# A change to a kernel

A Trainium2 kernel in Tile. Each change is traced through the code before it is run; then its result is given, and at the end why.

## The inputs

From the reference program:

~~~python
kernel_name = 'mk_metaformer_d1_conv_nchw256_00edd8'
~~~

The reference program's inputs, by name, type and shape:

~~~text
x: float32 [4, 256, 32, 32]
L0_conv_norm_w: float32 [256]
L0_conv_norm_b: float32 [256]
L0_conv_skip_scale: float32 [1]
L0_conv_m_inw: float32 [4, 256, 64]
L0_conv_m_convw: float32 [4, 128, 4]
L0_conv_m_convb: float32 [4, 128]
L0_conv_m_xpw: float32 [4, 36, 128]
L0_conv_m_dtw: float32 [4, 128, 4]
L0_conv_m_dtb: float32 [4, 128]
L0_conv_m_alog: float32 [4, 128, 16]
L0_conv_m_d: float32 [4, 128]
L0_conv_m_outw: float32 [4, 64, 128]
L0_conv_qdw_w: float32 [4, 64, 3]
L0_conv_qdw_b: float32 [4]
L0_conv_qpw_w: float32 [4, 4, 1]
L0_conv_qpw_b: float32 [4]
L0_conv_rdw_w: float32 [256, 1, 3]
L0_conv_rdw_b: float32 [256]
L0_conv_rpw_w: float32 [256, 256, 1]
L0_conv_rpw_b: float32 [256]
L0_conv_fdw_w: float32 [512, 1, 3]
L0_conv_fdw_b: float32 [512]
L0_conv_fpw_w: float32 [256, 512, 1]
L0_conv_fpw_b: float32 [256]
L0_conv_lc_w: float32 [256, 1, 3]
L0_conv_lc_b: float32 [256]
L0_conv_attn_inw: float32 [768, 256]
L0_conv_attn_inb: float32 [768]
L0_conv_attn_outw: float32 [256, 256]
L0_conv_attn_outb: float32 [256]
L0_conv_lgn_w: float32 [256]
L0_conv_lgn_b: float32 [256]
L0_conv_fc_w: float32 [256, 512]
L0_conv_fc_b: float32 [256]
L0_conv_dwc_w: float32 [256, 1, 3, 3]
L0_conv_dwc_b: float32 [256]
L0_conv_proj_w: float32 [256, 256]
L0_conv_proj_b: float32 [256]
L0_ffn_Wg: float32 [256, 8]
L0_ffn_bg: float32 [8]
L0_ffn_W1: float32 [8, 256, 1024]
L0_ffn_b1: float32 [8, 1024]
L0_ffn_W2: float32 [8, 1024, 256]
L0_ffn_b2: float32 [8, 256]
~~~

## The kernel

This version passes the check below. Parts that the changes do not touch are left out, as marked.

~~~python
from contextlib import ExitStack
import concourse.bass as bass
import concourse.tile as tile
from concourse import mybir
from concourse.bass import ds, ts
from concourse.masks import make_identity
from concourse._compat import with_exitstack
F32 = mybir.dt.float32
AF = mybir.ActivationFunctionType
ALU = mybir.AluOpType
AX = mybir.AxisListType
P = 128
C = 256
NC2 = C // P
HH = WW = 32
N = HH * WW
HALF = 512
NB, DM, DIN, DS, DTR, KC = 4, 64, 128, 16, 4, 4
NHEAD, HD = 8, 32
NE, DFF = 8, 1024
NHC = DFF // P
LEFT = KC - 1
_VECS = [
# ... lines 24 to 29 left out
_AT = {}
# ... lines 31 to 34 left out
NCOL = _ncol
SPAN, INVERSE, ADDED = 1e18, 1e12, 1e-19
LATE, LATEST = 4, 3
LOG_EXP = "natural_log_exp_and_others"
@with_exitstack
def kernel_body(ctx: ExitStack, tc: tile.TileContext, *args):
    nc = tc.nc
    B = args[0].shape[0]
    fpool = ctx.enter_context(tc.tile_pool(name="flag", bufs=1))
    sums = fpool.tile([P, 2, B * 4], F32, name="sums")
    bad = fpool.tile([1, 1], mybir.dt.int32, name="bad")
    network(tc, *args, sums=sums, bad=bad)
    again = nc.values_load(
        bad[0:1, 0:1], min_val=0, max_val=1, skip_runtime_bounds_check_because="0 or 1"
    )
    with tc.If(again > 0):
        network(tc, *args)
# ... lines 52 to 79 left out
):
    nc = tc.nc
    shifted = sums is None
    B = x.shape[0]
    cpool = ctx.enter_context(tc.tile_pool(name="consts", bufs=1))
    psum = ctx.enter_context(tc.tile_pool(name="psum", bufs=8, space=bass.MemoryType.PSUM))
    def ps_tile(name):
        return psum.tile([P, HALF], F32, tag="ps", name=name)
    dram = ctx.enter_context(tc.tile_pool(name="x1_dram", bufs=1, space=bass.MemoryType.DRAM))
    XL = [dram.tile([P, NC2, N], F32, name=f"XL_{b}") for b in range(B)]
    V = cpool.tile([P, NCOL], F32, name="V")
    nc.scalar.dma_start(V, vecs)
    def col(name, i=0, rows=slice(0, P)):
        at = _AT[name] + i
        return V[rows, at : at + 1]
    ident = cpool.tile([P, P], F32, name="ident")
    make_identity(nc, ident)
    ones_mean = cpool.tile([P, P], F32, name="ones_mean")
    nc.gpsimd.memset(ones_mean, 1.0 / C)
    eps6 = cpool.tile([P, 1], F32, name="eps6")
    nc.gpsimd.memset(eps6, 1e-6)
    eps5 = cpool.tile([P, 1], F32, name="eps5")
    nc.gpsimd.memset(eps5, 1e-5)
    eps11 = cpool.tile([P, 1], F32, name="eps11")
    nc.gpsimd.memset(eps11, 1e-11)
    added = cpool.tile([P, 1], F32, name="added")
    nc.gpsimd.memset(added, ADDED)
    one = cpool.tile([P, 1], F32, name="one")
# ... lines 108 to 112 left out
    with tc.tile_pool(name="w_conv", bufs=1) as wp, tc.tile_pool(
        name="act8", bufs=8
    ) as act8, tc.tile_pool(name="act4", bufs=7) as act4, tc.tile_pool(
        name="act2", bufs=17
    ) as act2, tc.tile_pool(name="steps", bufs=2) as actd, tc.tile_pool(
        name="steps4", bufs=6
    ) as acts, tc.tile_pool(name="rows", bufs=3) as actc, tc.tile_pool(
        name="small", bufs=1
    ) as small, tc.tile_pool(
        name="spread", bufs=2, space=bass.MemoryType.DRAM
    ) as spread:
        XN = {}
        def place_xn(b):
            xn = XN[b] = act8.tile([P, NC2, N + LEFT], F32, tag="a8", name=f"xn_{b}")
            nc.gpsimd.memset(xn[:, :, 0:LEFT], 0.0)
            for c in range(NC2):
                nc.sync.dma_start(xn[:, c, LEFT:], x[b, ts(c, P), :])
        place_xn(0)
        later = []
        def load(ap, name, eng=None):
            t = wp.tile(list(ap.shape), F32, name=name)
            if eng is None:
                later.append((t, ap))
            else:
                eng.dma_start(t, ap)
            return t
# ... lines 139 to 144 left out
        qdwT_s = wp.tile([P, NC2 * 3 * NB + 32 - NB], F32, name="qdwT_s")
        qpwT_s = wp.tile([P, C], F32, name="qpwT_s")
        qdw_b = wp.tile([P, 1], F32, name="qdw_b")
# ... lines 148 to 150 left out
        wqkT_s = wp.tile([P, NC2, 4, P], F32, name="wqkT_s")
        qk_b = wp.tile([P, 4], F32, name="qk_b")
        vb = wp.tile([P, NC2], F32, name="vb")
        ob = wp.tile([P, NC2], F32, name="ob")
        prb = wp.tile([P, NC2], F32, name="prb")
        fcm = wp.tile([P, 2 * NC2, 1], F32, name="fcm")
        fcb = wp.tile([P, NC2], F32, name="fcb")
# ... lines 158 to 232 left out
        GD, GS = DIN // 32, DS // 4
        states = [ts(i, 32) for i in range(4)]
        quads = wp.tile([P, 32], F32, name="quads")
        nc.vector.tensor_reduce(quads, ident.rearrange("p (s g) -> p g s", s=4), AX.X, ALU.add)
        A = wp.tile([P, GD, NB, GS], F32, name="A")
        inwk = wp.tile([P, NC2, KC, DIN], F32, name="inwk")
        wdt = wp.tile([P, NB, DIN], F32, name="wdt")
        al = act4.tile([P, GD, NB * DS], F32, tag="a4", name="al")
# ... lines 241 to 243 left out
        dtw_s = act4.tile([DTR, NB, DIN], F32, tag="a4", name="dtw_s")
        nc.scalar.dma_start(dtw_s, dtwT)
        def weights():
            for n in range(NB):
# ... lines 248 to 254 left out
                )
                taps = ps(f"taps_{n}")
                nc.tensor.matmul(
                    taps, ones, diag.rearrange("p k d -> p (k d)"), start=True, stop=True
# ... lines 259 to 266 left out
            for n in range(NB):
                xp = ps(f"xpw_{n}")
                nc.tensor.transpose(xp[0:DTR, 0:P], xpwT_s[:, n, 0:DTR], ident)
                xpw = a2(f"xpw_s_{n}", DTR)
                nc.scalar.copy(xpw[:, 0:P], xp[0:DTR, 0:P])
                yield 1
                wd = ps(f"wd_{n}")
                nc.tensor.matmul(wd[:, 0:P], xpw[:, 0:P], dtw_s[:, n, :], start=True, stop=True)
                nc.scalar.copy(wdt[:, n, :], wd[:, 0:P])
# ... lines 276 to 285 left out
        def ps(name):
            return psum.tile([P, HALF], F32, tag="ps", name=name)
        def a8(name):
            return act8.tile([P, NC2, N], F32, tag="a8", name=name)
        def a8_padded(name):
            t = act8.tile([P, NC2, N + 2], F32, tag="a8", name=name)
            nc.gpsimd.memset(t[:, :, 0:1], 0.0)
            nc.gpsimd.memset(t[:, :, N + 1 : N + 2], 0.0)
            return t
        def a4(name):
            return act4.tile([P, N], F32, tag="a4", name=name)
        def a2(name, rows=P):
            return act2.tile([rows, HALF], F32, tag="a2", name=name)
        def half(h):
            return ts(h, HALF)
        loaded = [None]
        def log_exp():
            if loaded[0] != LOG_EXP:
                nc.scalar.preload_act_table_set(LOG_EXP)
                loaded[0] = LOG_EXP
        def root(r, var, eps, scale=1.0):
            log_exp()
            nc.scalar.activation(r, var, AF.Ln, bias=eps, scale=scale)
            nc.scalar.activation(r, r, AF.Exp, scale=-0.5)
        def product(name, w, co, chunks):
            out = ps(name)
            for ci, chunk in enumerate(chunks):
                nc.tensor.matmul(
                    out, w[:, ci, ts(co, P)], chunk, start=(ci == 0), stop=(ci == len(chunks) - 1)
                )
            return out
        def column_mean(name, chunks):
            out = ps(name)
            for ci, chunk in enumerate(chunks):
                nc.tensor.matmul(
                    out, ones_mean, chunk, start=(ci == 0), stop=(ci == len(chunks) - 1)
                )
            return out
        def in_turn(items, make, use, lag=2, every=1):
            made, lag = [], lag // every
            for at in range(len(items) + lag):
                if at >= lag:
                    use(items[at - lag], made[at - lag])
                if at < len(items):
                    made.append(make(items[at]))
                yield every
        CO_H = [(co, h) for co in range(NC2) for h in range(2)]
        def depthwise3(dst, c, src, c_src, w, wi, bias):
            nc.scalar.activation(
                dst[:, c, :], src[:, c_src, 0:N], AF.Identity, bias=bias, scale=col(w, 3 * wi)
            )
            yield 1
            for k in (1, 2):
                nc.vector.scalar_tensor_tensor(
                    dst[:, c, :], src[:, c_src, k : k + N], col(w, 3 * wi + k), dst[:, c, :],
                    ALU.mult, ALU.add,
                )
                yield 1
        def edge(d):
            return slice(max(0, -d), HH - max(0, d)), slice(max(0, d), HH - max(0, -d))
        XM = {}
        def first_normalised():
            xn = XN[0]
            def part(c, h):
                return xn[:, c, ds(LEFT + h * HALF, HALF)]
# ... lines 351 to 377 left out
            def part(c, h):
                return xn[:, c, ds(LEFT + h * HALF, HALF)]
            yield 4
            def centre(h, mean):
                for c in range(NC2):
                    nc.vector.tensor_tensor(part(c, h), part(c, h), mean, ALU.subtract)
# ... lines 384 to 411 left out
        T = {}
        LEAD = 3
        NSTEP = GS * GD
        def where(n):
            return n // 2, slice((n % 2) * DM, (n % 2) * DM + DM)
        def project_u(b, n, h):
            c, rows = where(n)
            up = T[b, n, h, "up"] = ps(f"up_{b}_{n}_{h}")
            for k in range(KC):
                nc.tensor.matmul(
                    up, inwk[rows, c, k, :], XN[b][rows, c, ds(k + h * HALF, HALF)],
                    start=(k == 0), stop=(k == KC - 1),
                )
        def project_z(b, n, h):
            c, rows = where(n)
            zp = T[b, n, h, "zp"] = ps(f"zp_{b}_{n}_{h}")
            nc.tensor.matmul(
                zp, inwT_s[rows, c, ts(1, DIN)], XN[b][rows, c, ds(LEFT + h * HALF, HALF)],
                start=True, stop=True,
            )
        def copy_z(b, n, h):
            if h == 0:
                T[b, n, "z"] = a4(f"z_{b}_{n}")
            nc.scalar.copy(T[b, n, "z"][:, half(h)], T[b, n, h, "zp"])
        def silu(b, n):
            u = T[b, n, "u"] = a4(f"u_{b}_{n}")
            for h in range(2):
                nc.scalar.activation(
                    u[:, half(h)], T[b, n, h, "up"], AF.Silu, bias=col("convb", n)
                )
            for at in T.pop("z", []) + [(b, n, "z")]:
                nc.scalar.activation(T[at], T[at], AF.Silu)
            loaded[0] = None
            log_exp()
        def project_dt(b, n, h):
            dtp = T[b, n, h, "dtp"] = ps(f"dtp_{b}_{n}_{h}")
            nc.tensor.matmul(
                dtp, wdt[:, n, :], T[b, n, "u"][:, half(h)], start=True, stop=True
            )
        def softplus(b, n, h):
            dtp = T[b, n, h, "dtp"]
            low = T[b, n, h, "low"] = a2(f"low_{b}_{n}_{h}")
            over = T[b, n, h, "over"] = a2(f"over_{b}_{n}_{h}")
            nc.scalar.activation(low, dtp, AF.Abs, bias=col("dtb", n))
            nc.scalar.activation(over, dtp, AF.Relu, bias=col("dtb", n))
            nc.scalar.activation(low, low, AF.Exp, scale=-1.0)
            nc.scalar.activation(low, low, AF.Ln, bias=one)
        def sum_dt(b, n, h, eng=nc.gpsimd):
            both = T[b, n, h, "dt"] = actd.tile([P, 2, HALF], F32, tag="dt", name=f"dt_{b}_{n}_{h}")
            eng.tensor_tensor(both[:, 0, :], T[b, n, h, "low"], T[b, n, h, "over"], ALU.add)
        def times_u(b, n, h, eng=nc.gpsimd):
            both = T[b, n, h, "dt"]
            eng.tensor_tensor(
                both[:, 1, :], both[:, 0, :], T[b, n, "u"][:, half(h)], ALU.mult
            )
        def spread_dt(b, n, h, g):
            t = T[b, n, h, "dts", g] = acts.tile(
                [P, 2, HALF], F32, tag="dts", name=f"dts_{b}_{n}_{h}_{g}"
            )
            for r in states:
                nc.sync.dma_start(t[r], T[b, n, h, "dt"][ts(g, 32)])
        def project_c(b, n, h):
            cp = T[b, n, h, "cp"] = ps(f"cp_{b}_{n}_{h}")
            nc.tensor.matmul(
                cp[0:DS], xpwT_s[:, n, DTR + DS :], T[b, n, "u"][:, half(h)], start=True, stop=True
            )
        def copy_c(b, n, h):
            c_rows = a2(f"c_{b}_{n}_{h}", DS)
            nc.scalar.copy(c_rows, T[b, n, h, "cp"][0:DS])
            cd = T[b, n, h, "cd"] = spread.tile([DS, HALF], F32, tag="cd", name=f"cd_{b}_{n}_{h}")
            nc.sync.dma_start(cd, c_rows)
        def spread_c(b, n, h, q):
            t = T[b, n, h, "cs", q] = actc.tile([P, HALF], F32, tag="cs", name=f"cs_{b}_{n}_{h}_{q}")
            for i, r in enumerate(states):
                s = 4 * q + i
                nc.sync.dma_start(t[r], T[b, n, h, "cd"][s : s + 1, :].to_broadcast([32, HALF]))
        def spread_b(b, n, h, q):
            bs = T[b, n, h, "bs", q] = ps(f"bs_{b}_{n}_{h}_{q}")
            for i, r in enumerate(states):
                s = DTR + 4 * q + i
                nc.tensor.matmul(
                    bs[r], xpwT_s[:, n, s : s + 1].to_broadcast([P, 32]),
                    T[b, n, "u"][:, half(h)], start=True, stop=True,
                )
        def decay(b, n, h, i):
            q, g = divmod(i, GD)
            dA = T[b, n, h, "dA", i] = a2(f"dA_{b}_{n}_{h}_{i}")
            nc.scalar.activation(
                dA, T[b, n, h, "dts", g][:, 0, :], AF.Exp, scale=A[:, g, n, q : q + 1]
            )
        def step(b, n, h, i):
            q, g = divmod(i, GD)
            dBu = ps(f"dBu_{b}_{n}_{h}_{i}")
            nc.vector.tensor_tensor(
                dBu, T[b, n, h, "dts", g][:, 1, :], T[b, n, h, "bs", q], ALU.mult
            )
            hs = T[b, n, h, "hs", i] = a2(f"hs_{b}_{n}_{h}_{i}")
            if h == 0 and i == 0:
                T[b, n, "last"] = small.tile([P, NSTEP], F32, tag="last", name=f"last_{b}_{n}", bufs=2)
            last = T[b, n, "last"][:, i : i + 1]
            nc.vector.tensor_tensor_scan(
                hs, T[b, n, h, "dA", i], dBu, 0.0 if h == 0 else last, ALU.mult, ALU.add
            )
            if h == 0:
                nc.gpsimd.tensor_copy(last, hs[:, HALF - 1 : HALF])
            nc.gpsimd.tensor_tensor(hs, hs, T[b, n, h, "cs", q], ALU.mult)
        def sums_of(b, n, h, q):
            if q == 0:
                T[b, n, h, "yp"] = ps(f"yp_{b}_{n}_{h}")
            for g in range(GD):
                nc.tensor.matmul(
                    T[b, n, h, "yp"][ts(g, 32)], quads, T[b, n, h, "hs", q * GD + g],
                    start=(q == 0), stop=(q == GS - 1),
                )
        def gather(b, n, h):
            y = T[b, n, h, "y"] = a2(f"y_{b}_{n}_{h}")
            nc.vector.scalar_tensor_tensor(
                y, T[b, n, "u"][:, half(h)], col("dskip", n), T[b, n, h, "yp"], ALU.mult, ALU.add
            )
            nc.gpsimd.tensor_tensor(y, y, T[b, n, "z"][:, half(h)], ALU.mult)
        def project_out(b, n, h):
            _, rows = where(n)
            op = T[b, n, h, "op"] = ps(f"op_{b}_{n}_{h}")
            nc.tensor.matmul(op[rows], moutT_s[:, n, :], T[b, n, h, "y"], start=True, stop=True)
        def add_skip(b, n, h):
            c, rows = where(n)
            if n == 0 and h == 0:
                XM[b] = a8_padded(f"xm_{b}")
            nc.vector.scalar_tensor_tensor(
                XM[b][rows, c, ds(1 + h * HALF, HALF)], XN[b][rows, c, ds(LEFT + h * HALF, HALF)],
                col("skip", 0, rows), T[b, n, h, "op"][rows], ALU.mult, ALU.add,
            )
        before = {
            1: [(sums_of, GS - 1)], 3: [(gather,)], 6: [(project_out,)], 8: [(add_skip,)],
        }
        behind = {
            0: [(project_dt,)], 2: [(softplus,)], 4: [(sum_dt,)], 5: [(times_u,)],
            10: [(spread_dt, 0)], 11: [(spread_dt, 1)], 13: [(spread_b, 0), (spread_dt, 2), (spread_c, 0)],
            14: [(spread_dt, 3)],
        }
        group = [
            {
                3: [(project_z, 0)], 5: [(copy_z, 0)], 6: [(project_z, 1)], 8: [(copy_z, 1)],
                9: [(project_u, 0)], 10: [(project_u, 1)], 12: [(silu,)],
            },
            {3: [(project_c, 0)], 5: [(copy_c, 0)], 7: [(project_c, 1)], 9: [(copy_c, 1)]},
        ]
        parts = [(b, n, h) for b in range(B) for n in range(NB) for h in range(2)]
        def first_part():
            u = T[0, 0, "u"] = a4("u_0_0")
            for h in range(2):
# ... lines 563 to 568 left out
                if h == 0:
# ... lines 570 to 572 left out
                    times_u(0, 0, 0, nc.vector)
                    for g in range(GD):
                        spread_dt(0, 0, 0, g)
            for h in range(2):
                project_c(0, 0, h)
                copy_c(0, 0, h)
            spread_c(0, 0, 0, 0)
            spread_b(0, 0, 0, 0)
            for h in range(2):
                project_z(0, 0, h)
                copy_z(0, 0, h)
            T["z"] = [(0, 0, "z")]
            for i in range(LEAD):
                decay(0, 0, 0, i)
        def scan(at, i, stop):
            b, n, h = parts[at]
            q, g = divmod(i, GD)
            if at > 0:
                for what, *args in before.get(i, ()):
                    if parts[at - 1] not in finished:
                        what(*parts[at - 1], *args)
            if at + 1 < len(parts):
                for what, *args in behind.get(i, ()):
                    if what is not spread_b or not stop:
                        what(*parts[at + 1], *args)
            nb, nn = (b, n + 1) if n + 1 < NB else (b + 1, 0)
            if nb < B:
                for what, *args in group[h].get(i, ()):
                    what(nb, nn, *args)
            if g == 1 and q + 1 < GS:
                spread_b(b, n, h, q + 1)
            if g == 0 and q + 1 < GS:
                spread_c(b, n, h, q + 1)
            if g == 1 and q > 0:
                sums_of(b, n, h, q - 1)
            ahead = i + LEAD
            if ahead < NSTEP:
                decay(b, n, h, ahead)
            elif at + 1 < len(parts) and not stop:
                decay(*parts[at + 1], ahead - NSTEP)
            step(b, n, h, i)
        finished = set()
        def finish_part(at):
            part = parts[at]
            finished.add(part)
            sums_of(*part, GS - 1)
            yield 1
            gather(*part)
            yield 2
            project_out(*part)
            yield 1
            add_skip(*part)
            yield 1
        def resume(at):
            spread_b(*parts[at], 0)
            for i in range(LEAD):
                decay(*parts[at], i)
        XM2 = {}
        def convolutions(b):
            xl = XM2[b] = a8_padded(f"xl_{b}")
            nc.sync.dma_start(xl[:, :, 1 : N + 1], XL[b])
            yield 4
            d = [a8(f"d4_{b}_{i}") for i in range(2)]
            for c in range(NC2):
                yield from depthwise3(d[0], c, xl, c, "fdw_w", c, col("fdw_b", c))
            while not T.get(("whole", b)):
                yield 1
            xm = XM.pop(b)
            qd, qs = ps(f"qd_{b}"), a2(f"qs_{b}")
            for k in range(3):
                for i in range(4):
                    h, c = divmod(i, 2)
                    nc.tensor.matmul(
                        qd[ts(i, 32)], qdwT_s[:, ds((3 * c + k) * NB, 32)],
                        xm[:, c, ds(k + h * HALF, HALF)],
                        start=(k == 0), stop=(k == 2),
                    )
                yield 1 if k else 0
            yield 1
            nc.scalar.activation(qs, qd, AF.Identity, bias=qdw_b)
            yield 1
            def gate(c):
                gp = []
                for h in range(2):
                    gp.append(ps(f"gp_{b}_{c}_{h}"))
                    r = ts(h, 64)
                    nc.tensor.matmul(
                        gp[h], qpwT_s[r, ts(c, P)], qs[r], start=True, stop=True
                    )
                return gp
            gs = []
            def sigmoid(c, gp):
                gs.append(a4(f"g_{b}_{c}"))
                for h in range(2):
                    nc.scalar.activation(
                        gs[c][:, half(h)], gp[h], AF.Sigmoid, bias=col("qpw_b", c)
                    )
                loaded[0] = None
                log_exp()
# ... lines 672 to 679 left out
            def residual(at, r):
                co, h = at
                inner = xm[:, co, ds(1 + h * HALF, HALF)]
                nc.vector.scalar_tensor_tensor(inner, r, col("rpw_b", co), inner, ALU.add, ALU.add)
# ... lines 684 to 699 left out
            def mixed(at, r):
                co, h = at
                inner = xl[:, co, ds(1 + h * HALF, HALF)]
                nc.vector.scalar_tensor_tensor(inner, r, col("fpw_b", co), inner, ALU.add, ALU.add)
            yield from in_turn(
                CO_H, lambda at: product(
                    f"fp_{b}_{at[0]}_{at[1]}", fpwT_s, at[0],
                    [d[ci // 2][:, ci % 2, half(at[1])] for ci in range(4)],
                ), mixed, lag=2 if b == B - 1 else 4, every=1 if b == B - 1 else 2,
            )
            yield from prepared(b)
        def largest(b, g, q, k):
            each = small.tile([P, 4, N // P, 2], F32, tag="each", name=f"each_{b}_{g}")
            for i in range(4):
                r = ts(i, HD)
                for qt in range(N // P):
                    for h in range(2):
                        sp = ps(f"sp_{b}_{g}_{i}_{qt}_{h}")
                        nc.tensor.matmul(
                            sp, q[r, ts(qt, P)], k[r, half(h)], start=True, stop=True
# ... lines 720 to 723 left out
            mneg = small.tile([P, 4 * N // P, 1], F32, tag="mneg", name=f"mneg_{b}_{g}")
            nc.vector.tensor_reduce(
                mneg, each.rearrange("p i t h -> p (i t) h"), AX.X, ALU.min
            )
            tp = ps(f"mT_{b}_{g}")
            nc.tensor.transpose(tp[0 : 4 * N // P, 0:P], mneg.rearrange("p i a -> p (i a)"), ident)
            mT = small.tile([4 * N // P, P], F32, tag="mT", name=f"mT_{b}_{g}")
# ... lines 731 to 738 left out
        OT, XLOC, QKV = {}, {}, {}
        NK = N // P
        def prepared(b):
            xm2 = XM2[b]
            v8 = a8(f"v8_{b}").rearrange("p c (t x) -> p (c t) x", x=C)
            def values(t2):
                vp = ps(f"vp_{b}_{t2}")
                for t in range(2):
                    for ci in range(NC2):
                        nc.tensor.matmul(
                            vp[:, ts(t, C)], xm2[:, ci, ds(1 + (2 * t2 + t) * P, P)],
                            wvT_s[:, ci, :], start=(ci == 0), stop=(ci == NC2 - 1),
                        )
                return vp
# ... lines 753 to 772 left out
        def attention(b):
            v8, qk = QKV.pop(b)
            rows = [
                largest(b, g, qk[g][:, 0, :], qk[g][:, 1, :]) if shifted else None
                for g in range(2)
            ]
            yield 1
            steps = [(g, h, kt) for g in range(2) for h in range(2) for kt in range(NK)]
            def logits(g, h, kt):
                q, k = qk[g][:, 0, :], qk[g][:, 1, :]
                sts = [ps(f"st_{b}_{g}_{h}_{kt}_{i}") for i in range(4)]
                for i in range(4):
                    r = ts(i, HD)
                    nc.tensor.matmul(
                        sts[i], k[r, ts(kt, P)], q[r, half(h)], start=True, stop=not shifted
                    )
                    if shifted:
# ... lines 790 to 800 left out
            def sum_pair():
                kt, acc, es = pairs.pop()
                for i in range(4):
                    nc.tensor.matmul(
                        acc[ts(i, HD)], ones[:, 0:HD], es[i], start=(kt == 1), stop=(kt == NK - 1)
                    )
            def end_block(g, h, values, total):
                low, out = a2(f"low_{b}_{g}_{h}"), OT[b][g][:, half(h)]
                at = (2 * b + g) * 2 + h
                keep = [None, None] if shifted else [sums[:, i, at : at + 1] for i in range(2)]
                nc.scalar.activation(low, total, AF.Copy, accum_out=keep[0])
                nc.scalar.activation(low, low, AF.Ln, bias=added)
                nc.scalar.activation(low, low, AF.Exp, scale=-1.0, accum_out=keep[1])
                nc.vector.tensor_tensor(out, values, low, ALU.mult)
            for at, (g, h, kt) in enumerate(steps):
                es = ahead
                if at + 1 < len(steps):
                    ahead = logits(*steps[at + 1])
                if kt == 0:
                    accs = [ps(f"av_{b}_{g}_{h}_{w}") for w in range(2)]
                for i in range(4):
                    nc.tensor.matmul(
# ... lines 823 to 827 left out
                if kt % 2 == 0:
                    first = es
                else:
                    for i in range(4):
                        nc.vector.tensor_tensor(first[i], first[i], es[i], ALU.add)
                    pairs.append((kt, accs[1], first))
                    if ending:
                        end_block(*ending.pop())
                if kt == NK - 1:
                    ending.append((g, h, *accs))
                if at == len(steps) - 3:
                    T["attended", b] = True
                yield 1
            sum_pair()
            yield 1
            end_block(*ending.pop())
            yield 1
        def local(b):
            yield 3
            XLOC[b] = a8(f"xloc_{b}")
            for c in range(NC2):
                yield from depthwise3(XLOC[b], c, XM2[b], c, "lc_w", c, col("lc_b", c))
            del XM2[b]
        XC = {}
        def pace(b, ticks):
            if b == B - 1:
                T["pace",] = ticks
        def inverse_deviation(name, xc, alone):
            r = a4(f"r_{name}")
            def squares(h):
                sq = [a2(f"sq_{name}_{h}_{c}") for c in range(NC2)]
                for c in range(NC2):
                    nc.scalar.activation(sq[c], xc[:, c, half(h)], AF.Square)
                return sq
            if alone:
# ... lines 863 to 870 left out
                yield 1
            else:
                for h in range(2):
                    sq = squares(h)
# ... lines 875 to 883 left out
        def joined(b):
            xloc, oT = XLOC.pop(b), OT.pop(b)
            pace(b, PACE["product"])
            xglo = a8(f"xglo_{b}")
# ... lines 888 to 899 left out
            yield from in_turn(
# ... lines 901 to 904 left out
                lambda at, r: nc.scalar.activation(
                    xc[:, at[0], half(at[1])], r, AF.Identity, bias=fcb[:, at[0] : at[0] + 1]
                ), lag=3 if b < B - 2 else 2,
            )
            T["joining", b] = True
# ... lines 910 to 918 left out
        def around(b):
            xc = XC.pop(b)
            mv = small.tile([P, NC2, 2], F32, tag="mv", name=f"mv_{b}")
            for c in range(NC2):
                st = small.tile([P, 2, 6], F32, tag="bn", name=f"bn_{b}_{c}", bufs=2)
# ... lines 924 to 927 left out
            rs = small.tile([P, NC2, 2], F32, tag="rs", name=f"rs_{b}")
# ... lines 929 to 937 left out
            for c in range(NC2):
                xz.append(
                    act4.tile([P, HH, WW], F32, tag="a4", name=f"xz_{b}_{c}")
# ... lines 941 to 950 left out
                for k in (0, 1, 2, 3, 5, 6, 7, 8):
                    acc = xi[:, c, :].rearrange("p (i j) -> p i j", j=WW)
                    (to_i, at_i), (to_j, at_j) = (edge(d - 1) for d in divmod(k, 3))
                    nc.vector.scalar_tensor_tensor(
                        acc[:, to_i, to_j], xz[c][:, at_i, at_j], col("dwc_w", 9 * c + k),
                        acc[:, to_i, to_j], ALU.mult, ALU.add,
                    )
                    yield 1 if k % 2 else 0
        def sent_off(b):
            xc = XC.pop(b)
            if b == B - 2:
                yield 6
            def centre(h, mean):
                for c in range(NC2):
                    nc.vector.tensor_tensor(
                        xc[:, c, half(h)], xc[:, c, half(h)], mean, ALU.subtract
                    )
# ... lines 968 to 976 left out
            def residual(at, r):
                co, h = at
                inner = xr[:, co, half(h)]
                nc.vector.scalar_tensor_tensor(
                    inner, r, prb[:, co : co + 1], inner, ALU.add, ALU.add
                )
# ... lines 983 to 989 left out
            for ticks in experts.dispatch(
                b, xr, act8.tile(experts.XR, F32, tag="a8", name=f"XR_{b}"), root,
# ... lines 992 to 998 left out
        def tiles():
            order = [(s, i) for s, n in enumerate(experts.SERIES) for i in range(n)]
            order = order[: len(order) - LATE]
            got, xs, tables = {}, {}, experts.tables
            def temp(name, shape):
                return act2.tile(shape, F32, tag="a2", name=name)
            experts.count_up(0, temp)
            yield 5
            def known(n):
                return experts.counted >= B - 3 + order[n][0]
            def sent(n):
                return T.get(("sent", B - 3 + order[n][0]))
            tables_of = set()
            def table(n):
                tables_of.add(n)
                if order[n][1] == 0:
                    tables.append(experts.series(order[n][0], temp))
            def load(n):
                s, i = order[n]
                if n == 0:
                    w1 = [a8("w1_0")[:, :, 0:DFF]]
                    w2 = [a8("w2_0").rearrange("p c (k x) -> p (c k) x", x=C)]
                else:
                    w = [
                        acts.tile([P, N], F32, tag="dts", name=f"w_{n}_{k}") for k in range(3)
                    ] + [actd.tile([P, N], F32, tag="dt", name=f"w_{n}_3")]
                    w1, w2 = w[0:2], [v.rearrange("p (k c) -> p k c", c=C) for v in w[2:4]]
                b2_s = actc.tile([P, C], F32, tag="cs", name=f"b2_{n}") if n else a2("b2_0")[:, 0:C]
                got[n] = experts.load(s, i, tables[s], w1, w2, b2_s)
            def rows(n):
                s, i = order[n]
                xs[n] = act4.tile([P, 2, experts.ROW], F32, tag="a4", name=f"xs_{n}")
                experts.rows(s, i, tables[s], xs[n])
            def front(n):
                s, i = order[n]
                got[n] += experts.front(
                    n, i, tables[s], xs.pop(n),
                    act4.tile([P, NC2, experts.T], F32, tag="a4", name=f"xT_{n}"),
                )
            def ahead(n, at):
                if n == len(order):
                    return
                if n in got and len(got[n]) > 4:
                    return
                if n in xs and n in got and at >= 5:
                    front(n)
                    return
                if known(n) and n not in tables_of:
                    table(n)
                if n not in xs and sent(n):
                    rows(n)
                if n not in got and known(n):
                    load(n)
            for n in range(len(order)):
                while n not in got or len(got[n]) == 4:
                    ahead(n, NHC)
                    yield 4
                if order[n] in ((0, 2), (1, 2)):
                    experts.count_up(order[n][0] + 1, temp)
                while not T.get(("scanned",)):
                    yield 1
                while T.get(("hold",)):
                    T["held",] = True
                    yield 1
                hs = act8.tile([P, NHC, experts.T], F32, tag="a8", name=f"hs_{n}")
                for at, _ in enumerate(experts.tile(
                    n, got[n], hs, act4.tile([P, 2, C], F32, tag="a4", name=f"ys_{n}")
# ... lines 1066 to 1071 left out
        ALL = {
# ... lines 1073 to 1077 left out
        def start(*what):
            running.extend([tick, w] for w in what)
        def beat():
            nonlocal tick
            tick += 1
            for one_ in list(running):
                while one_[0] <= tick:
                    try:
                        one_[0] += max(next(one_[1]), 0)
                    except StopIteration:
                        running.remove(one_)
                        break
        def drain():
            while running:
                beat()
        def one_by_one(*what):
            for w in what:
                yield from w
        def behind_flag(flag, what):
            while not T.get(flag):
                yield 1
            yield from what
        def flagged(what, *flag):
            yield from what
            T[flag] = True
        def until(*flag):
            while not T.get(flag):
                beat()
        def whole(b):
            T["whole", b] = True
        PARTS = 2 * NB
        PACE = {
            "convolutions": 1.4, "product": 2, "norm": 1.1, "taps": 0.67, "routing": 1.2, "rows": 1
        }
        with tc.manual_schedule(engines=ALL):
# ... lines 1113 to 1116 left out
            for b in range(B):
                for p in range(PARTS):
                    at = b * PARTS + p
                    stop = b > 0 and p == PARTS // 2 - 1 or at == len(parts) - 1
                    if b == 0 and p == 1:
                        start(later_weights())
                    if b == 0 and p == 2:
                        start(normalised(1))
                    if b > 0 and p == 0:
                        start(convolutions(b - 1))
                    if at == len(parts) - 1:
                        start(tiles())
                    for i in range(NSTEP):
                        scan(at, i, stop)
                        if b > 0 and p == 0 and i == 9:
                            whole(b - 1)
                        beat()
                    if b > 0 and p == PARTS // 2 - 1:
                        drain()
                        start(
                            one_by_one(attention(b - 1), joined(b - 1)), finish_part(at),
                            one_by_one(
                                local(b - 1), *([around(b - 2)] if b > 1 else []),
                                *([normalised(b + 1)] if 1 < b < B - 1 else []),
                            ),
# ... lines 1142 to 1166 left out
    if not shifted:
        with tc.tile_pool(name="judge", bufs=1) as jp:
            most = jp.tile([P, 1], F32, name="most")
# ... lines 1170 to 1177 left out
def queue_behind(tc, ins, other):
    tc.add_manual_dep(
        ins.ins, other.ins.name,
        mybir.DependencyInfo(mybir.DependencyClass.NoSync, mybir.DependencyReason.DATA),
        reason="order of one queue",
    )
class Experts:
    T = 256
    SERIES = (8, 8, 23)
    NT = N // P
    ROW = C + 4
    XR = [P, NT, ROW]
    def __init__(self, ctx, tc, psum, B, b1, ident, eps5, ones_mean, Wg, bg, W1, W2, b2, out):
        nc = self.nc = tc.nc
        self.tc, self.psum, self.b1, self.ident, self.eps5 = tc, psum, b1, ident, eps5
        self.W1, self.W2, self.b2, self.out = W1, W2, b2, out
        self.B = B
        T, NT = self.T, self.NT
        NTOK = self.NTOK = B * N
        self.NTILE = NTOK * 2 // T + NE - 1
        PITCH = self.PITCH = NTOK + T
        self.SPARE = NE * PITCH
        md = ctx.enter_context(
            tc.tile_pool(name="moe_dram", bufs=1, space=bass.MemoryType.DRAM)
        )
        self.XS = md.tile([self.SPARE + T, self.ROW], F32, name="XS")
        self.Y = md.tile([NTOK + T, C], F32, name="Y")
        m0 = self.m0 = ctx.enter_context(tc.tile_pool(name="moe0", bufs=1))
        blank = self.blank = m0.tile([P, T // P, self.ROW], F32, name="blank")
# ... lines 1207 to 1215 left out
        Wg_s = m0.tile([P, NC2, NE], F32, name="Wg_s")
        nc.gpsimd.dma_start(Wg_s, Wg)
        bg_s = self.bg_s = m0.tile([P, NE], F32, name="bg_s")
        nc.gpsimd.dma_start(bg_s, bg.partition_broadcast(P))
        gm = psum.tile([P, HALF], F32, tag="ps", name="gm")
# ... lines 1221 to 1224 left out
        Wg_c = self.Wg_c = m0.tile([P, NC2, NE], F32, name="Wg_c")
        for c in range(NC2):
            nc.vector.tensor_tensor(Wg_c[:, c, :], Wg_s[:, c, :], gm[:, 0:NE], ALU.subtract)
        def numbers(name, pattern, base, multiplier=0):
            t = m0.tile([P, NT, NE], F32, name=name)
            nc.gpsimd.iota(
                t, pattern, base=base, channel_multiplier=multiplier,
                allow_small_or_imprecise_dtypes=True,
            )
            return t
        self.num = numbers("num", [[0, NT], [1, NE]], -NE)
        self.region = numbers("region", [[0, NT], [PITCH, NE]], 0)
        self.every = m0.tile([P, P], F32, name="every")
        nc.gpsimd.memset(self.every, 1.0)
        self.before = m0.tile([P, P], F32, name="before")
# ... lines 1240 to 1243 left out
        self.follows = m0.tile([P, NE, NT], F32, name="follows")
        nc.gpsimd.memset(self.follows, 1.0)
        nc.gpsimd.memset(self.follows[:, :, 0:1], 0.0)
        self.count = m0.tile([P, NE, B + 1], F32, name="count")
# ... lines 1248 to 1254 left out
        self.apart = m0.tile([P, 1], F32, name="apart")
        self.blank_rows(self.SPARE)
    def blank_rows(self, at):
        ins = self.nc.scalar.dma_start(
            self.XS[ds(at, self.T), :].rearrange("(n p) c -> p n c", p=P), self.blank
        )
        for other in self.sent + self.read:
            self.tc.declare_no_dep(ins.ins, other.ins, reason="no two share a row")
        self.sent.append(ins)
    def blank_ends(self):
        nc, B = self.nc, self.B
        ends = self.m0.tile([P, NE, 1], mybir.dt.int32, name="ends_i")
# ... lines 1267 to 1285 left out
        at = self.s1(f"at{tagname}")
# ... lines 1287 to 1295 left out
    def all_e(self, a):
        return a.to_broadcast([P, self.NT, NE])
    def s3(self, name):
        return self.m0.tile([P, self.NT, NE], F32, tag=name, name=name)
    def s1(self, name):
        return self.m0.tile([P, self.NT, 1], F32, tag=name, name=name)
    def dispatch(self, b, X1, XR, root, log_exp):
        nc, tc, psum, m0, NT = self.nc, self.tc, self.psum, self.m0, self.NT
        s1, s3, all_e = self.s1, self.s3, self.all_e
        def bank(name):
            return psum.tile([P, HALF], F32, tag="ps", name=name)
        mv = m0.tile([P, NT, 2], F32, tag="mv", name=f"mv_{b}")
        for t2 in range(NT // 2):
# ... lines 1309 to 1319 left out
            for t in (2 * t2, 2 * t2 + 1):
                st = m0.tile([P, 6], F32, tag="st", name=f"st_{b}_{t}", bufs=3)
# ... lines 1322 to 1358 left out
        W = NT * NE
# ... lines 1360 to 1380 left out
        tot = m0.tile([P, NE, NT], F32, tag="tot", name=f"tot_{b}")
        nc.vector.tensor_copy(tot, cp[:, W : 2 * W].rearrange("p (t e) -> p e t", e=NE))
        upto = m0.tile([P, NE, NT], F32, tag="upto", name=f"upto_{b}")
# ... lines 1384 to 1388 left out
        acc = m0.tile([P, NE, NT], F32, tag="acc", name=f"acc_{b}")
# ... lines 1390 to 1403 left out
        to = m0.tile([P, 2, NT], mybir.dt.int32, tag="to", name=f"to_{b}", bufs=2)
# ... lines 1405 to 1426 left out
    def follow(self, ins, others, reason):
        kind = mybir.DependencyInfo(
            mybir.DependencyClass.Sync, mybir.DependencyReason.DATA
        )
        for other in others:
            self.tc.add_manual_dep(ins.ins, other.ins.name, kind, reason=reason)
# ... lines 1433 to 1445 left out
    def tiles_of(self, temp, name, rows, steps):
        nc, K = self.nc, self.NTOK // self.T
        nc.vector.tensor_tensor(steps, rows.to_broadcast([P, NE, K]), steps, ALU.is_gt)
        ntile = temp(f"ntile_{name}", [P, 1, NE])
        nc.vector.tensor_reduce(ntile.rearrange("p a e -> p e a"), steps, AX.X, ALU.add)
        return ntile
    def table(self, temp, keep, name, n, ntile, which, done=None):
# ... lines 1453 to 1459 left out
        S = [P, n, NE]
# ... lines 1461 to 1478 left out
        table = self.m0.tile([P, 2, n], mybir.dt.int32, name=f"table_{name}")
# ... lines 1480 to 1484 left out
    def kept(self, name, shape):
        return self.m0.tile(shape, F32, name=name)
    def series(self, s, temp):
        nc, B, T, n = self.nc, self.B, self.T, self.SERIES[s]
        b = B - len(self.SERIES) + 1 + s
        last = b == B
        before = sum(self.SERIES[:s])
# ... lines 1492 to 1502 left out
        if last:
            self.used = self.m0.tile([P, 1], mybir.dt.int32, name="used")
# ... lines 1505 to 1516 left out
    def run(self, tables):
        tc, nc, n = self.tc, self.nc, self.SERIES[-1]
        s = len(self.SERIES) - 1
        with tc.tile_pool(name="moe2", bufs=2) as m2:
# ... lines 1521 to 1524 left out
            def whole_tile(i):
                j = self.NTILE - n + i
                w1 = m2.tile([P, NC2, DFF], F32, tag="w1", name=f"w1_{j}")
                w2 = m2.tile([P, NHC, C], F32, tag="w2", name=f"w2_{j}")
                got = self.load(
                    s, i, tables[s], [w1], [w2], m2.tile([P, C], F32, tag="b2", name=f"b2_{j}")
                )
                xs = m2.tile([P, 2, self.ROW], F32, tag="xs", name=f"xs_{j}")
                self.rows(s, i, tables[s], xs)
                got += self.front(
                    j, i, tables[s], xs, m2.tile([P, NC2, self.T], F32, tag="xT", name=f"xT_{j}")
                )
                for _ in self.tile(
                    j, got, m2.tile([P, NHC, self.T], F32, tag="hs", name=f"hs_{j}"),
                    m2.tile([P, 2, C], F32, tag="ys", name=f"ys_{j}"),
# ... lines 1540 to 1550 left out
        nc, tc, T = self.nc, self.tc, self.T
# ... lines 1552 to 1566 left out
    def load(self, s, i, table, w1, w2, b2_s):
# ... lines 1568 to 1583 left out
        b1_s = self.m0.tile([P, 1, NHC], F32, tag="b1", name=f"b1_{s}_{i}", bufs=2)
# ... lines 1585 to 1591 left out
    def front(self, j, i, table, xs, xT):
        nc, psum, m0, T = self.nc, self.psum, self.m0, self.T
        expert, _ = table
        xp = psum.tile([P, HALF], F32, tag="ps", name=f"xp_{j}")
# ... lines 1596 to 1599 left out
        late = m0.tile([P, 2, 1], F32, tag="late", name=f"late_{j}", bufs=2)
# ... lines 1601 to 1603 left out
        wgt = m0.tile([P, 2, 1], F32, tag="wgt", name=f"wgt_{j}", bufs=4)
        nc.vector.tensor_tensor(wgt, late, xs[:, :, C + 2 : C + 3], ALU.mult)
        nc.vector.tensor_tensor(wgt, wgt, xs[:, :, C + 1 : C + 2], ALU.add)
        dest = m0.tile([P, 2, 1], mybir.dt.int32, tag="dest", name=f"dest_{j}", bufs=4)
        nc.vector.tensor_copy(dest, xs[:, :, C : C + 1])
        return [xT, wgt, dest]
    def tile(self, j, got, hs, ys):
        nc, psum, T = self.nc, self.psum, self.T
        w1, w2, b2_s, b1_s, xT, wgt, dest = got
        for k2 in range(NHC // 2):
            hp = psum.tile([P, 2, T], F32, tag="ps", name=f"h_{j}_{k2}")
            for i in range(2):
                k = 2 * k2 + i
                for c in range(NC2):
                    nc.tensor.matmul(
                        hp[:, i, :], w1(c, k), xT[:, c, :], start=(c == 0), stop=(c == NC2 - 1)
                    )
            for i in range(2):
                k = 2 * k2 + i
                nc.scalar.activation(hs[:, k, :], hp[:, i, :], AF.Gelu, bias=b1_s[:, 0, k : k + 1])
            yield
        yp = psum.tile([P, HALF], F32, tag="ps", name=f"y_{j}")
        for t in range(2):
            for k in range(NHC):
                nc.tensor.matmul(
                    yp[:, ts(t, C)], hs[:, k, ts(t, P)], w2(k), start=(k == 0), stop=(k == NHC - 1)
                )
                if k % 4 == 3:
                    yield
        nc.vector.tensor_tensor(
            ys, yp[:, 0 : 2 * C].rearrange("p (t c) -> p t c", t=2),
            b2_s.rearrange("p (a c) -> p a c", a=1).to_broadcast([P, 2, C]), ALU.add,
        )
        for t in range(2):
            nc.vector.tensor_scalar(ys[:, t, :], ys[:, t, :], wgt[:, t, :], None, ALU.mult)
        added = []
        for t in range(2):
            if t:
                nc.gpsimd.memset(self.apart, 0.0)
            ins = nc.gpsimd.indirect_dma_start(
                out=self.Y[:, :],
                out_offset=bass.IndirectOffsetOnAxis(ap=dest[:, t, :], axis=0),
                in_=ys[:, t, :], in_offset=None, compute_op=ALU.add,
            )
            for other in added:
                self.tc.declare_no_dep(ins.ins, other.ins, reason="no two share a row")
            self.follow(ins, self.added, "a row may be added to by both")
            added.append(ins)
        self.added = added
    def bring_back(self, b, m2):
        nc, NT = self.nc, self.NT
        y = m2.tile([P, NT, C], F32, tag="yy", name=f"yy_{b}", bufs=self.B)
# ... lines 1656 to 1660 left out
        o = m2.tile([P, NC2, N], F32, tag="o", name=f"o_{b}")
        for h in range(2):
            for c in range(NC2):
                op = self.psum.tile([P, HALF], F32, tag="ps", name=f"op_{b}_{c}_{h}")
# ... lines 1665 to 1679 left out
    def T(w):
        return w.T.reshape(-1, P, w.shape[0]).transpose(1, 0, 2)
    def vec(v):
        return v.reshape(-1, P).T
    def taps(w):
        t = w.reshape(w.shape[0] // P, P, -1)
        return t.transpose(1, 0, 2).reshape(P, -1)
# ... lines 1687 to 1739 left out
def kernel(**inputs):
# ... lines 1741 to 1746 left out
    for name, a in _layout(inputs).items():
        a = _np.ascontiguousarray(a)
        arrays[f"in_{name}_dram"] = a
        args.append(
            nc.dram_tensor(
# ... lines 1752 to 1755 left out
    args.append(nc.dram_tensor("out_0_dram", (shape[0], C, N), F32, kind="ExternalOutput").ap())
# ... lines 1757 to 1761 left out
~~~

## The check

Each version is built for the chip and then run in the instruction-level simulator with its race detector on. The run must end, and the outputs must be finite and agree with the reference within bounds. A version can fail by a data race, a semaphore race, a deadlock, NaN or inf, wrong values, a read of memory that it has not written, or a refusal by the build. The simulator fills memory that was never written with NaN and refuses most reads of bytes that still belong to an earlier tile. Tile gives a tile its slot at its first write; tiles of one tag take their slots in the order in which the code first writes them, while other ready work may be reordered; a deadlock over slots is found when the kernel is built.

## Change 1, to the kernel above

~~~diff
--- before.py
+++ after.py
@@ -499,12 +499,15 @@
             nc.scalar.activation(
                 dA, T[b, n, h, "dts", g][:, 0, :], AF.Exp, scale=A[:, g, n, q : q + 1]
             )
+        def inflow(b, n, h, i):
+            q, g = divmod(i, GD)
+            dBu = T[b, n, h, "dBu", i] = ps(f"dBu_{b}_{n}_{h}_{i}")
+            nc.vector.tensor_tensor(
+                dBu, T[b, n, h, "dts", g][:, 1, :], T[b, n, h, "bs", q], ALU.mult
+            )
         def step(b, n, h, i):
             q, g = divmod(i, GD)
-            dBu = ps(f"dBu_{b}_{n}_{h}_{i}")
-            nc.vector.tensor_tensor(
-                dBu, T[b, n, h, "dts", g][:, 1, :], T[b, n, h, "bs", q], ALU.mult
-            )
+            dBu = T.pop((b, n, h, "dBu", i))
             hs = T[b, n, h, "hs", i] = a2(f"hs_{b}_{n}_{h}_{i}")
             if h == 0 and i == 0:
                 T[b, n, "last"] = small.tile([P, NSTEP], F32, tag="last", name=f"last_{b}_{n}", bufs=2)
@@ -584,6 +587,7 @@
             T["z"] = [(0, 0, "z")]
             for i in range(LEAD):
                 decay(0, 0, 0, i)
+            inflow(0, 0, 0, 0)
         def scan(at, i, stop):
             b, n, h = parts[at]
             q, g = divmod(i, GD)
@@ -610,6 +614,10 @@
                 decay(b, n, h, ahead)
             elif at + 1 < len(parts) and not stop:
                 decay(*parts[at + 1], ahead - NSTEP)
+            if i + 1 < NSTEP:
+                inflow(b, n, h, i + 1)
+            elif at + 1 < len(parts) and not stop:
+                inflow(*parts[at + 1], 0)
             step(b, n, h, i)
         finished = set()
         def finish_part(at):
@@ -627,6 +635,7 @@
             spread_b(*parts[at], 0)
             for i in range(LEAD):
                 decay(*parts[at], i)
+            inflow(*parts[at], 0)
         XM2 = {}
         def convolutions(b):
             xl = XM2[b] = a8_padded(f"xl_{b}")
~~~

### Trace

1. The hunks in order.
 - `inflow` is new. It allocates `dBu` (tag `ps`, one 2 KiB bank), stores it in `T[b, n, h, "dBu", i]`, and does the VectorE multiply.
 - `step` now pops that tile instead of making it.
 - `first_part` adds `inflow(0, 0, 0, 0)`.
 - `scan` adds `inflow` of i+1, or of the next part's 0, before `step`.
 - `resume` adds `inflow(*parts[at], 0)`.

2. Is every key made before its pop? `first_part` makes step 0 of part 0. Trip i=0 makes 1 and pops 0; i=7 makes 8 and pops 7; i=15 makes the next part's 0 and pops 15. With `stop`, i=15 makes nothing and `resume` is the maker. The call to `resume` is left out, but its decays for steps 0 to LEAD-1 were already needed at that place. The keys balance.

3. Are the operands of the earlier multiply written by then? At i=3 it reads `bs` 1, made at i=1 by `if g == 1 and q + 1 < GS`. At i=7 and 11 it reads `bs` 2 and 3, made at i=5 and 9. At i=15 it reads the next part's `bs` 0 (made at 13) and `dts` 0 (made at 10). All come earlier in the code, and Tile carries the waits.

4. Legality: the multiply still has two SBUF/PSUM inputs, only `bs` being in PSUM, and an fp32 output in PSUM. The Trainium skill's PSUM page allows VectorE one tensor input from PSUM, so this stands. The shapes stay [128, 512] fp32, exactly one bank.

5. The pool is `bufs=8`, so live banks matter. Before, a `dBu` lived only inside `step`. Now `dBu` i is live across the preceding beat and the front of trip i, and `dBu` i+1 is first written before the scan reads `dBu` i. Two are live at that point. In exchange, each `bs` dies one trip earlier.

6. Count for an h=0 part, at `inflow`.
 - i=1: previous `yp`, `bs` 0, `bs` 1, `dtp`, two `dBu` = 6.
 - i=6: `op` (6 to 8), second `zp` (6 to 8), `bs` 1, `bs` 2, `yp` (from 5), two `dBu` = 7.
 - i=10: two `up` (read at 12), `bs` 2, `bs` 3, `yp`, two `dBu` = 7.
 - i=15: next `bs` 0, `yp`, two `dBu` = 4.

 The old peak at i=6 and i=10 was 6. An h=1 part peaks at 6 now. Alone, the scan fits in 8.

7. What do the generators hold across a trip? `convolutions` starts at p=0. `yield 4` and six depthwise yields bring it to the beat of i=9, where `whole` is set, so `qd` is held across i=10: 7 + 1 = 8. That is the limit, and it fits.

8. `in_turn` with lag 2 keeps two made items over its yields: `use(items[at - lag], ...)` comes two items after `make`. With `lag=4, every=2`, `4 // 2` is again two. So `fp_` products hold two banks for several ticks, and a default-lag use whose `make` returns one bank holds two. An even part at i=6 or i=10 then needs 7 + 2 = 9 banks, where the old code needed exactly 8.

9. Would such an excess clear itself by another engine freeing a bank? Take i=10. `dBu` 11 waits for a bank on VectorE. `dBu` 10 is freed by scan 10, behind it in the same FIFO; `bs`, `yp` and products finished by `mixed` are also read by later VectorE work. The `up` banks are freed by `silu` on ScalarE at i=12, but ScalarE must first do the decay of step 14 at i=11. Its `dA` has tag `a2`, whose first writes keep code order, so it follows `hs` 10, the output of scan 10. The circle closes: `dBu` 11 waits on `silu`, `silu` on `dA` 14, `dA` 14 on `hs` 10, `hs` 10 on `dBu` 11. At i=6 the circle is the same, with `copy_z` at i=8 behind `dA` 10.

10. Does a two-bank hold meet such a trip? `normalised(1)` starts at p=2 of batch 0, an even part, and the visible `yield 4` puts its means near i=4 to 8; how it calls `in_turn` is left out. `convolutions` runs on past p=1, and `prepared` adds more. The second half of a batch runs `joined`, with lag 2 or 3. Their exact ticks are partly left out, so the meeting is likely rather than proved.

11. Values: the arithmetic is unchanged, and every first write precedes its reads, so races, NaN and wrong values have no source here. What remains is bank supply: one more live PSUM tile in a pool that overlapping work already brings to eight. The forecast is a slot deadlock found when the kernel is built, with a pass possible if no two-bank hold meets i=6 or i=10 of an even part.

Verdict before the run: it deadlocks (chance of passing: 27 in 100).

### Result

The version deadlocked.

~~~text
DeadlockException: Deadlock detected!
Tile dBu_1_1_0_7_2971 (needed by I-2972, InstTensorTensor from kernel.py::505) is waiting for a slot of tag 'ps' of pool 'psum' (bufs=8); all of that tag's slots are held by bs_1_1_0_1_2877, bs_1_1_0_2_2942, dBu_1_1_0_6_2954, fp_0_0_0_2919, fp_0_0_1_2960, op_1_0_1_2965, yp_1_1_0_2947, zp_1_2_1_2967.
Tile dts_1_1_1_2_3084 (needed by I-3085, InstDMACopy from kernel.py::472) is waiting for a slot of tag 'dts' of pool 'steps4' (bufs=6); all of that tag's slots are held by dts_1_1_0_0_2763, dts_1_1_0_1_2778, dts_1_1_0_2_2810, dts_1_1_0_3_2834, dts_1_1_1_0_3034, dts_1_1_1_1_3052.
If the tiles on a line above must be live at the same time, raise bufs= for their tag or give some of them another tag.
  line 1766, in kernel: with _tile.TileContext(nc) as tc:
~~~

## Trying a fix

Step 8 found it: the message's 'ps' line for dBu_1_1_0_7 is its nine-bank case at i=6, with fp_0_0_0 and fp_0_0_1. The fix must remove one bank there: bs_1_1_0_2 is unread until `inflow` 8, so it can follow `inflow` 7, the last reader of bs_1_1_0_1.

~~~diff
--- before.py
+++ after.py
@@ -604,6 +604,4 @@
                 for what, *args in group[h].get(i, ()):
                     what(nb, nn, *args)
-            if g == 1 and q + 1 < GS:
-                spread_b(b, n, h, q + 1)
             if g == 0 and q + 1 < GS:
                 spread_c(b, n, h, q + 1)
@@ -619,4 +617,6 @@
             elif at + 1 < len(parts) and not stop:
                 inflow(*parts[at + 1], 0)
+            if g == 2 and q + 1 < GS:
+                spread_b(b, n, h, q + 1)
             step(b, n, h, i)
         finished = set()
~~~

At i=6 the banks are `op`, `zp`, `bs` 1, `yp`, two `dBu` and two `fp`: eight. `bs` 2 then takes the bank that `inflow` 7 frees. At i=10 the sum is also eight, and `bs` is still written before `inflow` reads it at g=3. One extra bank remains at g=0 and after `resume`, where attention may hold many and the calling lines are left out. That is the main risk; a pass is more likely than not. Chance of passing: 66 in 100.

The patched version passed the check.

The run confirms that the deadlock is gone for the check; the patched version was not run on a chip. The patch cures the fault and keeps the early multiply. It gives up one trip of lead: inside a part, each later `bs` is made one trip before its first read instead of two. Besides g=0, one extra bank also remains at i=13 and 14, where the next part's `bs` 0 could wait until after `inflow` 15.

## Why change 1 failed

The rule is `bufs=8` in the code for tag `ps`, with first writes of a tag in code order: a ninth live tile passes only if some holder can be freed without work queued behind the new write. The kernel before change 1 was protected because `dBu` was made inside `step`, after the previous scan, so the same trip needed exactly eight banks. The `dts` line is likely a consequence.

On a chip. The build stops while the instructions are being ordered, so no program exists and nothing reaches a chip.

The trace in hindsight. The trace's verdict of a deadlock was right. Steps 6, 8 and 9 decided it, and they hold for i=6.

Step 10 rested on left-out lines of `normalised`, `convolutions` and `joined`, and could only call the meeting likely. The message settles it: the two-bank hold is the `fp_` pair of `convolutions(0)`, in the third part of batch 1. Whether i=10 would also have stuck without the patch was not run; the patched version passes that trip as well.

To carry over. When the first write of a tile in a shared tag is moved further ahead of its last reader, count that tag's live slots at each trip's peak together with what concurrent generators hold across yields. Then check whether any holder can be freed without work queued behind the new write.
